# A change to a kernel

A Trainium2 kernel in Tile. Each change is traced through the code before it is run; then its result is given, and at the end why.

## The inputs

The reference program's inputs, by name, type and shape:

~~~text
x: float32 [6250, 64]
src: int32 [206250]
dst: int32 [206250]
edge_attr_16: float32 [206250, 16]
edge_attr_32: float32 [206250, 32]
L0_gnn_W1: float32 [80, 64]
L0_gnn_b1: float32 [64]
L0_gnn_Wres: float32 [64, 64]
L0_gnn_bres: float32 [64]
L1_gnn_Wq0: float32 [64, 64]
L1_gnn_bq0: float32 [64]
L1_gnn_Wk0: float32 [64, 64]
L1_gnn_bk0: float32 [64]
L1_gnn_Wv0: float32 [64, 64]
L1_gnn_bv0: float32 [64]
L1_gnn_We0: float32 [32, 64]
L1_gnn_Ws0: float32 [64, 64]
L1_gnn_bs0: float32 [64]
L1_gnn_Wq1: float32 [64, 64]
L1_gnn_bq1: float32 [64]
L1_gnn_Wk1: float32 [64, 64]
L1_gnn_bk1: float32 [64]
L1_gnn_Wv1: float32 [64, 64]
L1_gnn_bv1: float32 [64]
L1_gnn_We1: float32 [32, 64]
L1_gnn_Ws1: float32 [64, 64]
L1_gnn_bs1: float32 [64]
L1_gnn_Wq2: float32 [64, 64]
L1_gnn_bq2: float32 [64]
L1_gnn_Wk2: float32 [64, 64]
L1_gnn_bk2: float32 [64]
L1_gnn_Wv2: float32 [64, 64]
L1_gnn_bv2: float32 [64]
L1_gnn_We2: float32 [32, 64]
L1_gnn_Ws2: float32 [64, 64]
L1_gnn_bs2: float32 [64]
L1_gnn_prelu_a: float32 []
~~~

## The kernel

This version passes the check below. Parts that the changes do not touch are left out, as marked.

~~~python
from contextlib import ExitStack
import concourse.bass as bass
import concourse.tile as tile
from concourse import mybir
from concourse.masks import make_identity
from concourse._compat import with_exitstack
F32 = mybir.dt.float32
BF16 = mybir.dt.bfloat16
I32 = mybir.dt.int32
AF = mybir.ActivationFunctionType
OP = mybir.AluOpType
AX = mybir.AxisListType
PSUM = bass.MemoryType.PSUM
SP = mybir.EngineType.SP
P = 128
N, E, D = 6250, 206250, 64
NB = 49
NP = NB * P
CH = 512
NCH = 404
EP = NCH * CH
T = EP // P
BIG = 1.0e30
LAYERS = 3
HEADS = (2, 2, 1)
WT = 16
# ... lines 27 to 39 stand in the diff
NG = NCH // G
@with_exitstack
def gnn_kernel(ctx: ExitStack, tc: tile.TileContext, x, src_t, dst_t, dst_row, ea16, ea32, eaT16, eaT32, w, out):
    nc = tc.nc
    cp = ctx.enter_context(tc.tile_pool(name="const", bufs=1))
    dr = ctx.enter_context(tc.tile_pool(name="dram", bufs=1, space=bass.MemoryType.DRAM))
    ident = cp.tile([P, P], F32, name="ident")
    make_identity(nc, ident)
    w0 = cp.tile([D + 1, 2 * D], F32, name="w0")
    nc.sync.dma_start(w0[:D, :D], w["L0_gnn_W1"][:D, :])
    nc.sync.dma_start(w0[D:D + 1, :D], w["L0_gnn_b1"][None, :])
    nc.sync.dma_start(w0[:D, D:], w["L0_gnn_Wres"])
    nc.sync.dma_start(w0[D:D + 1, D:], w["L0_gnn_bres"][None, :])
    wl = []
    for l in range(LAYERS):
        t = cp.tile([D + 1, 4 * D], F32, name=f"wl{l}")
        for i, s in enumerate("qkvs"):
            nc.sync.dma_start(t[:D, i * D:(i + 1) * D], w[f"L1_gnn_W{s}{l}"])
            nc.sync.dma_start(t[D:D + 1, i * D:(i + 1) * D], w[f"L1_gnn_b{s}{l}"][None, :])
        wl.append(t)
    slope = cp.tile([P, 1], F32, name="slope")
# ... lines 61 to 101 stand in the diff
        nc.vector.tensor_scalar(sb, fall, -BIG, None, op0=OP.mult)
        nc.scalar.dma_start(starts.rearrange("(w e) -> w e", e=WE), sb)
    with tc.If(nc.values_load(nbad_i[0:1, 0:1], min_val=0, max_val=2 * EP) == 0) as fits:
        windows(tc, x, src_t, dst_t, eaT16, eaT32, w, out, ident, w0, wl, slope, lrow, starts, base_i, base)
    with fits.Else():
        general(tc, x, src_t, dst_t, dst_row, ea16, ea32, eaT16, eaT32, w, out, ident, w0, wl, slope)
@with_exitstack
def windows(ctx: ExitStack, tc, x, src_t, dst_t, eaT16, eaT32, w, out, ident, w0, wl, slope, lrow, starts, base_i,
            base):
# ... lines 111 to 121 stand in the diff
        f = cp.tile(shape, F32, name=name)
        nc.vector.tensor_copy(f, i)
# ... lines 124 to 129 stand in the diff
    nc.vector.memset(eps, 1e-5)
    hts = [cp.tile([D + 1, P], F32, name=f"ht{i}") for i in range(2)]
    for t in hts:
        nc.vector.memset(t[D:D + 1, :], 1.0)
    for l in range(LAYERS):
        nc.vector.tensor_scalar(wl[l][:, :D], wl[l][:, :D], float(D // HEADS[l]) ** -0.5, None, op0=OP.mult)
    none = cp.tile([P, 2 * D], F32, name="none")
    nc.gpsimd.memset(none, 0.0)
    for l in range(1, LAYERS + 1):
        nc.scalar.dma_start(kvt[l][N:NP, :], none[:NP - N, :])
        nc.scalar.dma_start(kvt[l][NP:, :], none)
    w0blk = cp.tile([P, 8 * D], F32, name="w0blk")
    nc.gpsimd.memset(w0blk, 0.0)
    for j in range(8):
# ... lines 144 to 166 stand in the diff
    new = cp.tile([P, NS], F32, name="new")
    whole = cp.tile([P, NS], F32, name="whole")
    def masks():
        nc.vector.memset(keep, -BIG)
        full = GROUPS.count(ST // WT)
        for h in range(2):
            nc.sync.dma_start(keep[h * ST:(h + 1) * ST, :full, :P],
                              starts[:full * ST * P].rearrange("(s r e) -> r s e", r=ST, e=P))
            for s in range(full, NS):
                n = GROUPS[s] * WT
                nc.sync.dma_start(keep[h * ST:h * ST + n, s, :P],
                                  starts[GW[s] * WE:GW[s] * WE + n * P].rearrange("(r e) -> r e", e=P))
        nc.vector.tensor_copy(new, keep[:, :, 0])
        nc.vector.memset(keep[:, :, 0:1], -BIG)
        zero = cp.tile([P, P], BF16, name="zero")
        nc.vector.memset(zero, 0.0)
        nc.vector.memset(head[:, :, 0:1], 0.0)
        nc.vector.memset(tail[:, :, P - 1:], 0.0)
        for s in range(NS):
            nc.vector.tensor_tensor_scan(head[:, s, 1:], zero[:, 1:], keep[:, s, 1:P], 0.0, op0=OP.add, op1=OP.min)
        for s in range(NS):
# ... lines 188 to 199 stand in the diff
        nc.scalar.copy(at(1), r)
        nc.vector.tensor_sub(at(2), r, at(1))
    def project(wp, mp, h, l, wi):
        pt = mp.tile([D, P], F32, name="pt", tag="m")
        nc.tensor.transpose(pt, h, ident)
        ht = hts[wi % 2]
        nc.scalar.copy(ht[:D, :], pt)
        po = mp.tile([P, 4 * D], F32, name="po", tag="m")
# ... lines 208 to 219 stand in the diff
        nc.sync.dma_start(xs, x.rearrange("(b p) f -> p b f", p=P))
        hn = pool.tile([P, NB, D], F32, name="hn")
        m = pool.tile([P, NB], F32, name="ln_m")
        nc.vector.tensor_reduce(m, xs, axis=AX.X, op=OP.add)
        nc.vector.tensor_scalar(m, m, 1.0 / D, None, op0=OP.mult)
        nc.vector.tensor_sub(hn, xs, m[:, :, None].to_broadcast([P, NB, D]))
        sq = pool.tile([P, NB, D], F32, name="ln_sq")
        nc.scalar.activation(sq, hn, AF.Square)
        v = pool.tile([P, NB], F32, name="ln_v")
        nc.vector.tensor_reduce(v, sq, axis=AX.X, op=OP.add)
        nc.vector.tensor_scalar(v, v, 1.0 / D, 1e-5, op0=OP.mult, op1=OP.add)
        nc.scalar.activation(v, v, AF.Sqrt)
# ... lines 232 to 240 stand in the diff
            for b in range(nb):
                nc.tensor.transpose(pt[:, b * P:(b + 1) * P], hn[:, b0 + b, :], ident)
            hT = wp.tile([D + 1, 4 * P], F32, name="hT")
            nc.gpsimd.memset(hT[D:D + 1, :], 1.0)
            nc.scalar.copy(hT[:D, :nb * P], pt[:, :nb * P])
# ... lines 246 to 254 stand in the diff
        win = None
        for wi in range(NW):
            if wi % 4 == 0:
                n = min(4, NW - wi)
                ea = gp.tile([P, 4, 2, P], F32, name="ea0")
                for j in range(8):
# ... lines 261 to 303 stand in the diff
            nc.vector.tensor_scalar(m, m, -1.0 / D, None, op0=OP.mult)
            h = wp.tile([P, D], F32, name="hc")
            nc.vector.tensor_scalar(h, x1, m[:, 0:1], None, op0=OP.add)
            sq = wp.tile([P, D], F32, name="sq")
            v = wp.tile([P, 1], F32, name="v0")
            nc.scalar.activation(sq, h, AF.Square)
            nc.vector.tensor_reduce(v, sq, axis=AX.X, op=OP.add)
            nc.scalar.activation(v, v, AF.Sqrt, bias=eps[:, 0:1], scale=1.0 / D)
            nc.vector.reciprocal(v, v)
            hn = wp.tile([P, D], F32, name="hn0")
            nc.vector.tensor_scalar(hn, h, v[:, 0:1], 0.0, op0=OP.mult, op1=OP.max)
            project(wp, mp, hn, 0, wi)
        masks()
    def attention(l, gp, ep, sp, wp, pp, mp):
        H = HEADS[l]
        R = H * ST
        F = D + H
        C = D // H
# ... lines 322 to 328 stand in the diff
                nc.gpsimd.indirect_dma_start(
                    out=t[:, j, :], out_offset=None, in_=kvt[l + 1][:, :],
                    in_offset=bass.IndirectOffsetOnAxis(ap=srci[:, 4 * c + j:4 * c + j + 1], axis=0))
# ... lines 332 to 346 stand in the diff
            if k == 0:
                if wi == GW[s]:
                    als[s] = sp.tile([P, H, ST], F32, name="al")
                    if GROUPS[s] * WT < ST:
                        nc.vector.memset(als[s], 0.0)
                if wi + 1 < NW:
                    load(wi + 1)
            if c + AHEAD < NCH:
# ... lines 355 to 368 stand in the diff
            nc.vector.tensor_reduce(als[s][:, :, t0:t0 + 4].rearrange("p h j -> p j h"),
                                    prod.rearrange("p j (h c) -> p j h c", h=H), axis=AX.X, op=OP.add)
        def rows(s):
            g = sm[s] = {}
            pa = mp.tile([P, P], F32, name="pa", tag="m")
            nc.tensor.transpose(pa[:R, :], als.pop(s).rearrange("p h t -> p (h t)"), ident)
            a = g["a"] = sp.tile([P, P], F32, name="a")
            nc.scalar.copy(a[:R, :], pa[:R, :])
            f = sp.tile([P, P], F32, name="f")
            nc.vector.tensor_tensor_scan(f[:R, :], keep[:R, s, :P], a[:R, :], -BIG, op0=OP.add, op1=OP.max)
            m = g["m"] = sp.tile([P, P], F32, name="m")
            nc.vector.tensor_tensor_scan(m[:R, ::-1], keep[:R, s, P:0:-1], f[:R, ::-1], -BIG, op0=OP.add, op1=OP.max)
        def chain(s):
            g = sm[s]
            m = g["m"]
            pr = mp.tile([1, 4, R], F32, name="pr", tag="m")
            for i, col in enumerate((m[:R, P - 1:], m[:R, 0:1], whole[:R, s:s + 1], new[:R, s:s + 1])):
                nc.tensor.transpose(pr[:, i, :], col, ident[:R, :R])
            r = sp.tile([1, 4, H, ST], F32, name="r")
            nc.scalar.copy(r.rearrange("o i h t -> o (i h t)"), pr.rearrange("o i r -> o (i r)"))
            b = sp.tile([1, 2, H, ST + 1], F32, name="b")
            x = sp.tile([1, 2, H, ST + 1], F32, name="x")
            y = sp.tile([1, 2, H, ST + 1], F32, name="y")
            nc.gpsimd.memset(b, -BIG)
            nc.gpsimd.memset(y[:, 1], -BIG)
            nc.vector.tensor_add(b[:, 0, :, 1:], r[:, 2], r[:, 3])
            nc.vector.tensor_add(b[:, 1, :, :ST - 1], r[:, 2, :, :ST - 1], r[:, 3, :, 1:])
# ... lines 396 to 402 stand in the diff
            carry = sp.tile([1, H, 1], F32, name="carry", bufs=3)
            nt = GROUPS[s] * WT
            nc.vector.tensor_copy(carry, y[:, 0, :, nt:nt + 1])
            back = sp.tile([1, H, ST], F32, name="back")
            for h in range(H):
                nc.vector.tensor_tensor_scan(back[:, h, ::-1], b[:, 1, h, ST - 1::-1], r[:, 1, h, ::-1], -BIG,
                                             op0=OP.add, op1=OP.max)
            nc.vector.tensor_add(y[:, 0, :, :ST], y[:, 0, :, :ST], r[:, 3])
            nc.vector.tensor_add(y[:, 1, :, :ST - 1], back[:, :, 1:], r[:, 3, :, 1:])
# ... lines 412 to 423 stand in the diff
            pc = mp.tile([P, 4], F32, name="pc", tag="m")
            for i in range(2):
                for h in range(H):
                    nc.tensor.matmul(pc[h * ST:(h + 1) * ST, i:i + 1], y[:, i, h, :ST], one[:, 0:1],
                                     start=True, stop=True)
            col = sp.tile([P, 4], F32, name="col")
            nc.scalar.copy(col[:R, :2], pc[:R, :2])
            nc.vector.scalar_tensor_tensor(m[:R, :], head[:R, s, :], col[:R, 0:1], m[:R, :], op0=OP.add, op1=OP.max)
            nc.vector.scalar_tensor_tensor(m[:R, :], tail[:R, s, :], col[:R, 1:2], m[:R, :], op0=OP.add, op1=OP.max)
            nc.vector.tensor_sub(a[:R, :], a[:R, :], m[:R, :])
            nc.scalar.activation(a[:R, :], a[:R, :], AF.Exp)
            pa = mp.tile([P, P], F32, name="pt_a", tag="m")
            nc.tensor.transpose(pa[:, :R], a[:R, :], ident[:R, :R])
            e = g["e"] = sp.tile([P, H, ST], F32, name="ex")
            nc.scalar.copy(e.rearrange("p h t -> p (h t)"), pa[:, :R])
            if s > 0:
                ps = mp.tile([P, 4], F32, name="ps", tag="m")
                nc.tensor.matmul(ps[:, :H], one, g["scale"].rearrange("o h x -> o (h x)"), start=True, stop=True)
                sc = g["sc"] = sp.tile([P, H, 1], F32, name="sc")
                nc.scalar.copy(sc.rearrange("p h x -> p (h x)"), ps[:, :H])
        def sums(c):
            wi, k = divmod(c, WC)
# ... lines 446 to 458 stand in the diff
            u = ep.tile([P, 4, F], F32, name="u")
            nc.scalar.copy(u[:, :, D:], e)
# ... lines 461 to 478 stand in the diff
            sc = g["sc"]
            nc.vector.tensor_mul(win[:, :D].rearrange("p (h c) -> p h c", h=H),
                                 old[:, :D].rearrange("p (h c) -> p h c", h=H), sc.to_broadcast([P, H, C]))
# ... lines 482 to 490 stand in the diff
            hn = wp.tile([P, D], F32, name="hn")
            for h in range(H):
                f = slice(h * C, (h + 1) * C)
                nc.vector.scalar_tensor_tensor(hn[:, f], win[:, f], z[:, h:h + 1], skip[:, 0, f],
                                               op0=OP.mult, op1=OP.add)
            if not final:
                neg = wp.tile([P, D], F32, name="neg")
                nc.vector.tensor_scalar(neg, hn, 0.0, slope[:, 0:1], op0=OP.min, op1=OP.mult)
                nc.vector.scalar_tensor_tensor(hn, hn, 0.0, neg, op0=OP.max, op1=OP.add)
                project(wp, mp, hn, l + 1, wi)
            else:
                nc.vector.tensor_add(hn, hn, skip[:, 1])
                nc.sync.dma_start(fin[bass.ds(first_node(wi), P), :], hn)
        steps = {}
        ready = []
        for s in range(NS):
            c = (GW[s] + GROUPS[s]) * WC - 1
            for i, step in enumerate((rows, chain, columns)):
                steps.setdefault(c + i, []).append((step, s))
            ready += [c + 3] * (GROUPS[s] * WC)
# ... lines 511 to 514 left out
        for c in range(NCH + 4):
            if c < NCH:
                scores(c)
            for step, s in steps.get(c, ()):
                step(s)
            n = 0
            while nxt < NCH and ready[nxt] <= c and (n < 1 or (n < 2 and nxt + LAG < c + 1) or c >= NCH):
                sums(nxt)
# ... lines 523 to 525 left out
    for l in range(LAYERS):
        with tc.tile_pool(name=f"g{l + 1}", bufs=2) as gp, tc.tile_pool(name=f"e{l + 1}", bufs=3) as ep, \
                tc.tile_pool(name=f"s{l + 1}", bufs=2) as sp, tc.tile_pool(name=f"w{l + 1}", bufs=2) as wp, \
                tc.tile_pool(name=f"p{l + 1}", bufs=2, space=PSUM) as pp, \
                tc.tile_pool(name=f"m{l + 1}", bufs=2, space=PSUM) as mp:
            attention(l, gp, ep, sp, wp, pp, mp)
    nc.sync.dma_start(out, fin[:N, :])
@with_exitstack
def general(ctx: ExitStack, tc, x, src_t, dst_t, dst_row, ea16, ea32, eaT16, eaT32, w, out, ident, w0, wl, slope):
    nc = tc.nc
    cp = ctx.enter_context(tc.tile_pool(name="gconst", bufs=1))
    dr = ctx.enter_context(tc.tile_pool(name="gdram", bufs=1, space=bass.MemoryType.DRAM))
    qs = dr.tile([EP, D], F32, name="qs")
    res0 = dr.tile([EP, D], F32, name="res0")
    res = dr.tile([EP, D + 2], F32, name="res")
    kvt = dr.tile([NP, 2 * D], F32, name="kvt")
    ns = dr.tile([EP, 1], F32, name="ns")
    es16 = dr.tile([16, EP], F32, name="es16")
    es32 = dr.tile([32, EP], F32, name="es32")
    order = dr.tile([EP, 2], I32, name="order")
    sel = cp.tile([P, D + 2], F32, name="sel")
    nc.vector.tensor_copy(sel[:, :D], ident[:, D:])
    nc.vector.tensor_copy(sel[:, D:D + 1], ident[:, 0:1])
    nc.vector.tensor_copy(sel[:, D + 1:D + 2], ident[:, 32:33])
    hsum = {1: cp.tile([D, P], F32, name="hsum1"), 2: cp.tile([D, P], F32, name="hsum2")}
# ... lines 551 to 555 left out
    w0e = cp.tile([16, D], F32, name="w0e")
    nc.sync.dma_start(w0e, w["L0_gnn_W1"][D:, :])
    wle = []
    for l in range(LAYERS):
        te = cp.tile([32, 2 * D], F32, name=f"wle{l}")
        for i in range(2):
            nc.sync.dma_start(te[:, i * D:(i + 1) * D], w[f"L1_gnn_We{l}"])
        wle.append(te)
    srci = cp.tile([P, T], I32, name="srci")
    nc.sync.dma_start(srci, src_t)
    xs = cp.tile([P, NB, D], F32, name="xs")
    nc.sync.dma_start(xs, x.rearrange("(b p) f -> p b f", p=P))
    deg = cp.tile([P, NB], F32, name="deg")
    starti = cp.tile([P, NB], I32, name="starti")
    flagi = cp.tile([P, NB], I32, name="flagi")
    endi = cp.tile([P, NB], I32, name="endi")
    with tc.tile_pool(name="hist", bufs=2) as hp, tc.tile_pool(name="hist1", bufs=1) as h1, \
            tc.tile_pool(name="histp", bufs=1, space=PSUM) as pp:
        io_i = h1.tile([P, P], I32, name="io_i")
        nc.gpsimd.iota(io_i, pattern=[[1, P]], base=0, channel_multiplier=0)
        io = h1.tile([P, P], BF16, name="io")
        nc.vector.tensor_copy(io, io_i)
        dsti = h1.tile([P, T], I32, name="dsti")
        nc.sync.dma_start(dsti, dst_t)
        nc.sync.dma_start(es16, eaT16)
        nc.sync.dma_start(es32, eaT32)
        lo_i = h1.tile([P, T], I32, name="lo_i")
        hi_i = h1.tile([P, T], I32, name="hi_i")
        lo = h1.tile([P, T], BF16, name="lo")
        hi = h1.tile([P, T], BF16, name="hi")
        nc.vector.tensor_single_scalar(hi_i, dsti, 7, op=OP.logical_shift_right)
        nc.vector.tensor_copy(hi, hi_i)
        nc.vector.tensor_single_scalar(lo_i, dsti, 127, op=OP.bitwise_and)
        nc.vector.tensor_copy(lo, lo_i)
        cnt = pp.tile([P, NB], F32, name="cnt")
        TB = 16
        for t0 in range(0, T, TB):
            ol = hp.tile([P, TB, P], BF16, name="ol")
            oh = hp.tile([P, TB, NB], BF16, name="oh")
            nc.vector.tensor_tensor(ol, io[:, None, :].to_broadcast([P, TB, P]),
                                    lo[:, t0:t0 + TB, None].to_broadcast([P, TB, P]), op=OP.is_equal)
            nc.vector.tensor_tensor(oh, io[:, None, :NB].to_broadcast([P, TB, NB]),
                                    hi[:, t0:t0 + TB, None].to_broadcast([P, TB, NB]), op=OP.is_equal)
            for t in range(TB):
                nc.tensor.matmul(cnt, ol[:, t, :], oh[:, t, :], start=(t0 + t == 0), stop=(t0 + t == T - 1))
# ... lines 601 to 603 left out
        nc.gpsimd.affine_select(out=upto, in_=upto, compare_op=OP.is_ge, fill=0.0, base=0,
# ... lines 605 to 607 left out
        pin = pp.tile([P, NB], F32, name="pin")
        nc.tensor.matmul(pin, upto, deg, start=True, stop=True)
        ptot = pp.tile([P, NB], F32, name="ptot")
# ... lines 611 to 614 left out
        nc.vector.tensor_tensor_scan(cum, ones[:, :NB], tot, 0.0, op0=OP.mult, op1=OP.add)
# ... lines 616 to 619 left out
        nc.vector.tensor_scalar(none, deg, 0.0, float(1 << 22), op0=OP.is_equal, op1=OP.mult)
        first = h1.tile([P, NB], F32, name="first")
        nc.vector.tensor_sub(first, incl, deg)
        last = h1.tile([P, NB], F32, name="last")
        nc.vector.tensor_scalar(last, incl, -1.0, None, op0=OP.add)
        nc.vector.tensor_scalar(last, last, 0.0, None, op0=OP.max)
        for pos, dest, plain in ((first, starti, flagi), (last, endi, None)):
            at = h1.tile([P, NB], F32, name="at", bufs=2)
            nc.vector.tensor_add(at, pos, none)
            ai = h1.tile([P, NB], I32, name="ai", bufs=2)
            nc.vector.tensor_copy(ai, at)
            if plain is not None:
                nc.vector.tensor_copy(plain, ai)
            a, b, c = (h1.tile([P, NB], I32, name=f"bits{k}", bufs=2) for k in range(3))
# ... lines 634 to 637 left out
            nc.vector.tensor_tensor(dest, a, c, op=OP.bitwise_or)
# ... lines 639 to 643 left out
        for g in range(NG):
            nc.sync.dma_start(qs[g * G * CH:(g + 1) * G * CH, :].rearrange("(p r) f -> p (r f)", p=P), zc)
        scatter(tc, ns, flagi, lambda b: zc[:, :1])
        falls = h1.tile([P, T], I32, name="falls")
        after = h1.tile([P, T], I32, name="after")
        nc.sync.dma_start(falls, dst_row[:EP].rearrange("(p t) -> p t", p=P))
        nc.sync.dma_start(after, dst_row[1:].rearrange("(p t) -> p t", p=P))
        fallen = h1.tile([P, T], F32, name="fallen")
        nc.vector.tensor_tensor(fallen, falls, after, op=OP.is_gt)
        nfall = h1.tile([P, 1], F32, name="nfall")
        nc.vector.tensor_reduce(nfall, fallen, axis=AX.X, op=OP.add)
        pfall = pp.tile([P, 1], F32, name="pfall")
        nc.tensor.matmul(pfall, ones, nfall, start=True, stop=True)
        unsorted = h1.tile([P, 1], I32, name="unsorted")
        nc.vector.tensor_copy(unsorted, pfall)
        with tc.If(nc.values_load(unsorted[0:1, 0:1], min_val=0, max_val=EP) > 0):
            sort_edges(tc, dsti, lo_i, hi_i, first, srci, ea16, ea32, es16, es32, order, ident)
    def layernorm_relu(pool, src, dest):
        m = pool.tile([P, NB], F32, name="ln_m")
        nc.vector.tensor_reduce(m, src, axis=AX.X, op=OP.add)
        nc.vector.tensor_scalar(m, m, 1.0 / D, None, op0=OP.mult)
# ... lines 665 to 668 left out
        nc.vector.tensor_reduce(v, sq, axis=AX.X, op=OP.add)
# ... lines 670 to 673 left out
        nc.vector.tensor_scalar(dest, dest, 0.0, None, op0=OP.max)
    def project(pool, psum, h, wt, width, dest):
        for b0 in range(0, NB, 4):
            nb = min(4, NB - b0)
# ... lines 678 to 683 left out
            for b in range(nb):
                po = psum.tile([P, 4 * D], F32, name="pr_o")
# ... lines 686 to 688 left out
    with tc.tile_pool(name="n0", bufs=1) as pool:
        ar = pool.tile([P, NB, 2 * D], F32, name="ar")
        with tc.tile_pool(name="n0p", bufs=2, space=PSUM) as psum:
# ... lines 692 to 706 left out
    for l in range(LAYERS):
        with tc.tile_pool(name=f"n{l + 1}", bufs=1) as pool:
            pr = pool.tile([P, NB, 4 * D], F32, name="pr")
            with tc.tile_pool(name=f"n{l + 1}p", bufs=2, space=PSUM) as psum:
# ... lines 711 to 715 left out
        with tc.tile_pool(name=f"m{l + 1}", bufs=1) as pool:
# ... lines 717 to 737 left out
def sort_edges(tc, dsti, lo_i, hi_i, first, srci, ea16, ea32, es16, es32, order, ident):
    nc = tc.nc
    U = 4
    with tc.tile_pool(name="s1", bufs=1) as sp1, tc.tile_pool(name="s2", bufs=2) as sp, \
            tc.tile_pool(name="s1p", bufs=1, space=PSUM) as pp:
# ... lines 743 to 754 left out
        with tc.For_i(0, T, U) as t0:
# ... lines 756 to 758 left out
            row = sp.tile([P, U, 2], I32, name="s_row")
# ... lines 760 to 762 left out
            for u in range(U):
# ... lines 764 to 777 left out
                pb = pp.tile([P, NB], F32, name="s_b")
                nc.tensor.matmul(pb, lo_is, free, start=True, stop=True)
                at = sp.tile([P, NB], F32, name="s_at")
                nc.vector.tensor_mul(at, is_hi, pb)
                base = sp.tile([P, 1], F32, name="s_base")
                nc.vector.tensor_reduce(base, at, axis=AX.X, op=OP.add)
                nc.vector.tensor_add(place[:, u:u + 1], base, rank)
                pn = pp.tile([P, NB], F32, name="s_n")
# ... lines 786 to 793 left out
        with tc.For_i(0, T, U) as t0:
            row = sp.tile([P, U, 2], I32, name="o_row")
            nc.sync.dma_start(row, order[bass.ds(t0 * P, U * P), :].rearrange("(t p) c -> p t c", p=P))
            nc.vector.tensor_copy(srci[:, bass.ds(t0, U)], row[:, :, 0])
            at = sp.tile([P, U], I32, name="o_at")
# ... lines 799 to 834 left out
def edges0(tc, qs, ns, eaT, res0, we, ident):
    nc = tc.nc
    with tc.tile_pool(name="g0", bufs=2) as gp, tc.tile_pool(name="e0", bufs=3) as ep, \
            tc.tile_pool(name="e0p", bufs=2, space=PSUM) as pp:
        loaded, st = {}, {}
        def load(g):
            ea = gp.tile([16, G * CH], F32, name="ea0")
            nc.sync.dma_start(ea, eaT[:, g * G * CH:(g + 1) * G * CH])
            q = gp.tile([P, G, 4 * D], F32, name="q0")
            nc.sync.dma_start(q, qs[g * G * CH:(g + 1) * G * CH, :].rearrange("(c p j) f -> p c (j f)", p=P, j=4))
            loaded[g] = ea, q
        def front(c):
            if c % G == 0 and c // G + 1 < NG:
                load(c // G + 1)
            ea, q = loaded[c // G]
            k = c % G
            cs = slice(k * CH, (k + 1) * CH)
            nb = st["nb", c]
# ... lines 853 to 856 left out
            pq = pp.tile([D, CH], F32, name="pq0")
# ... lines 858 to 862 left out
            msg = ep.tile([D, CH], F32, name="msg")
# ... lines 864 to 867 left out
        def back(c):
            acc = ep.tile([D, CH], F32, name="acc0")
            nc.vector.tensor_tensor_scan(acc, st.pop(("nb", c)), st.pop(("msg", c)),
                                         0.0 if c == 0 else st["acc", c - 1][:, CH - 1:CH],
                                         op0=OP.mult, op1=OP.add)
            st["acc", c] = acc
            po = pp.tile([P, 4 * D], F32, name="po0")
# ... lines 875 to 887 left out
def edges(tc, qs, ns, kvt, srci, eaT, res, we, hsum, sel, ident):
    nc = tc.nc
    with tc.tile_pool(name="g", bufs=2) as gp, tc.tile_pool(name="e", bufs=3) as ep, \
            tc.tile_pool(name="ep3", bufs=3, space=PSUM) as pp3, tc.tile_pool(name="ep2", bufs=2, space=PSUM) as pp2, \
            tc.tile_pool(name="ep1", bufs=1, space=PSUM) as pp1:
        loaded, kvg, st = {}, {}, {}
        def load(g):
            ea = gp.tile([32, G * CH], F32, name="ea")
# ... lines 896 to 906 left out
        def front(c):
# ... lines 908 to 911 left out
            ea, q = loaded[c // G]
            k = c % G
            cs = slice(k * CH, (k + 1) * CH)
            nb = st.pop(("nb", c))
            if c + 2 < NCH:
                st["nb", c + 2] = flags(nc, ep, ns, c + 2, P)
            kv = kvg.pop(c)
            pq = pp2.tile([D, CH], F32, name="pq")
# ... lines 920 to 949 left out
        def back(c):
            z, pkv = st.pop(("z", c)), st.pop(("kv", c))
            nc.vector.tensor_mul(z[D:, 1, :], z[D:, 1, :], pkv[D:, :])
            acc = ep.tile([P, CH], F32, name="acc")
# ... lines 954 to 957 left out
            po = pp1.tile([P, 4 * (D + 2)], F32, name="po")
# ... lines 959 to 979 left out
def kernel(**inputs):
# ... lines 981 to 998 left out
    ea = [padded(inputs["edge_attr_16"], EP), padded(inputs["edge_attr_32"], EP)]
    ea16, ea32 = given("ea16", ea[0]), given("ea32", ea[1])
    eaT16, eaT32 = given("eaT16", ea[0].T), given("eaT32", ea[1].T)
# ... lines 1002 to 1007 left out
~~~

## The check

Each version is built for the chip and then run in the instruction-level simulator with its race detector on. The run must end, and the outputs must be finite and agree with the reference within bounds. A version can fail by a data race, a semaphore race, a deadlock, NaN or inf, wrong values, a read of memory that it has not written, or a refusal by the build. The simulator fills memory that was never written with NaN and refuses most reads of bytes that still belong to an earlier tile. Tile gives a tile its slot at its first write; tiles of one tag take their slots in the order in which the code first writes them, while other ready work may be reordered; a deadlock over slots is found when the kernel is built. The race detector takes semaphore waits and drains, with what follows from them, as order. Queue order serves between TensorE's matmuls and transposes, except in the row-tile case below; on another engine it does not order a compute instruction's write after an earlier compute instruction's read, whatever the distance. It also counts as data races, when nothing orders them, two engines on one PSUM bank and 32-partition quadrant, reads included; two matmuls from different row tiles of one tiling mode into one bank and quadrant; and two Pool instructions in which different Q7 cores both read or both write the same 16 partitions, the cores being counted from each operand's start partition. A wait on an engine's compute instruction covers its earlier compute instructions. Most reads of SBUF or PSUM bytes last written under another tensor's name are refused, padding included.

## Change 1, to the kernel above

~~~diff
--- before.py
+++ after.py
@@ -27,13 +27,13 @@
 WE = WT * P
 NW = T // WT
 WC = WT // 4
+CN = 32
 NR = NP + P
 ST = 64
 GROUPS = [4] * 24 + [2, 1, 1, 1]
 GW = [sum(GROUPS[:s]) for s in range(len(GROUPS))]
 NS = len(GROUPS)
 assert sum(GROUPS) == NW and max(GROUPS) * WT == ST
-QW = 96 + D
 LAG = 18
 AHEAD = 4
 G = 4
@@ -61,41 +61,47 @@
     nc.sync.dma_start(slope, w["L1_gnn_prelu_a"][None, :].to_broadcast([P, 1]))
     lrow = dr.tile([EP], BF16, name="lrow")
     starts = dr.tile([EP], BF16, name="starts")
-    base_i = cp.tile([1, NW], I32, name="base_i")
-    base = cp.tile([P, NW], F32, name="base")
+    base_i = cp.tile([1, NW, WC], I32, name="base_i")
+    base = cp.tile([P, NW, WC], F32, name="base")
     with tc.tile_pool(name="chk", bufs=1) as p, tc.tile_pool(name="chkp", bufs=1, space=PSUM) as pp:
         cur = p.tile([NW, WE], I32, name="cur")
         nc.sync.dma_start(cur, dst_row[1:].rearrange("(w e) -> w e", e=WE))
         prev = p.tile([NW, WE], I32, name="prev")
         nc.scalar.dma_start(prev, dst_row[:EP].rearrange("(w e) -> w e", e=WE))
-        ends = p.tile([NW, 2], F32, name="ends")
         after = p.tile([NW, 1], I32, name="after")
         nc.sync.dma_start(after[:NW - 1, :], dst_row[1:].rearrange("(w e) -> w e", e=WE)[1:, 0:1])
         nc.sync.dma_start(after[NW - 1:, :], dst_row[EP:][:, None])
-        nc.vector.tensor_copy(ends[:, 0:1], cur[:, 0:1])
-        nc.vector.tensor_copy(ends[:, 1:2], after)
+        ends = p.tile([NW, WC + 1], F32, name="ends")
+        nc.vector.tensor_copy(ends[:, :WC], cur.rearrange("w (c e) -> w c e", e=CH)[:, :, 0])
+        nc.vector.tensor_copy(ends[:, WC:], after)
         nc.vector.memset(ends[0:1, 0:1], 0.0)
-        bad = p.tile([NW, 2], F32, name="bad")
+        bad = p.tile([NW, WC + 2], F32, name="bad")
         fall = p.tile([NW, WE], F32, name="fall")
         nc.vector.tensor_tensor(fall, prev, cur, op=OP.is_gt)
-        nc.vector.tensor_reduce(bad[:, 0:1], fall, axis=AX.X, op=OP.add)
-        span = p.tile([NW, 1], F32, name="span")
-        nc.vector.tensor_sub(span, ends[:, 1:2], ends[:, 0:1])
-        nc.vector.tensor_single_scalar(bad[:, 1:2], span, float(P - 1), op=OP.is_gt)
+        nc.vector.tensor_reduce(bad[:, WC + 1:], fall, axis=AX.X, op=OP.add)
+        span = p.tile([NW, WC + 1], F32, name="span")
+        nc.vector.tensor_sub(span[:, :WC], ends[:, 1:], ends[:, :WC])
+        nc.vector.tensor_sub(span[:, WC:], ends[:, WC:], ends[:, 0:1])
+        nc.vector.tensor_single_scalar(bad[:, :WC], span[:, :WC], float(CN - 1), op=OP.is_gt)
+        nc.vector.tensor_single_scalar(bad[:, WC:WC + 1], span[:, WC:], float(P - 1), op=OP.is_gt)
         ones = p.tile([NW, P], F32, name="ones")
         nc.vector.memset(ones, 1.0)
-        pb = pp.tile([P, NW], F32, name="pb")
-        nc.tensor.matmul(pb, ends[:, 0:1].to_broadcast([NW, P]), ident[:NW, :NW], start=True, stop=True)
-        nc.vector.tensor_copy(base, pb)
-        nc.vector.tensor_copy(base_i, pb[0:1, :])
-        pbad = pp.tile([P, 2], F32, name="pbad")
+        pb = pp.tile([P, WC, NW], F32, name="pb")
+        for c in range(WC):
+            nc.tensor.matmul(pb[:, c, :], ends[:, c:c + 1].to_broadcast([NW, P]), ident[:NW, :NW],
+                             start=True, stop=True)
+        nc.vector.tensor_copy(base, pb.rearrange("p c w -> p w c"))
+        nc.vector.tensor_copy(base_i, base[0:1])
+        pbad = pp.tile([P, WC + 2], F32, name="pbad")
         nc.tensor.matmul(pbad, ones, bad, start=True, stop=True)
         nbad = p.tile([1, 1], F32, name="nbad")
         nc.vector.tensor_reduce(nbad, pbad[0:1, :], axis=AX.X, op=OP.add)
         nbad_i = cp.tile([1, 1], I32, name="nbad_i")
         nc.vector.tensor_copy(nbad_i, nbad)
         lb = p.tile([NW, WE], BF16, name="lb")
-        nc.vector.tensor_scalar(lb, cur, ends[:, 0:1], None, op0=OP.subtract)
+        for c in range(WC):
+            nc.vector.tensor_scalar(lb[:, c * CH:(c + 1) * CH], cur[:, c * CH:(c + 1) * CH], ends[:, c:c + 1], None,
+                                    op0=OP.subtract)
         nc.sync.dma_start(lrow.rearrange("(w e) -> w e", e=WE), lb)
         sb = p.tile([NW, WE], BF16, name="sb")
         nc.vector.tensor_tensor(fall, prev, cur, op=OP.not_equal)
@@ -111,11 +117,13 @@
     nc = tc.nc
     cp = ctx.enter_context(tc.tile_pool(name="wconst", bufs=1))
     dr = ctx.enter_context(tc.tile_pool(name="wdram", bufs=1, space=bass.MemoryType.DRAM))
-    qt = [dr.tile([NR, QW + D if l == 0 else QW], F32, name=f"qt{l}") for l in range(LAYERS + 1)]
+    qt = [dr.tile([NR, 3, D], BF16, name=f"qt{l}") for l in range(LAYERS + 1)]
+    st = [dr.tile([NR, 2 * D if l == 0 else D], F32, name=f"st{l}") for l in range(LAYERS + 1)]
     kvt = [None] + [dr.tile([NR, 2 * D], F32, name=f"kvt{l}") for l in range(1, LAYERS + 1)]
     x1t = dr.tile([NR, D], F32, name="x1t")
     fin = dr.tile([NR, D], F32, name="fin")
-    ohd = dr.tile([NW, P, WE], BF16, name="ohd")
+    ohd = dr.tile([NW, 3 * CN, WE], BF16, name="ohd")
+    ead = dr.tile([NW, P, WC, P], F32, name="ead")
     def iota(shape, name, pattern, mult):
         i = cp.tile(shape, I32, name=f"{name}_i")
         nc.gpsimd.iota(i, pattern=pattern, base=0, channel_multiplier=mult)
@@ -124,6 +132,9 @@
         return f
     row = iota([P, P], "row", [[1, P]], 0)
     pidx = iota([P, 1], "pidx", [[0, 1]], 1)
+    pmod = cp.tile([P, 1], F32, name="pmod")
+    for c in range(WC):
+        nc.vector.tensor_copy(pmod[c * CN:(c + 1) * CN, :], pidx[:CN, :])
     one = cp.tile([1, P], F32, name="one")
     nc.vector.memset(one, 1.0)
     eps = cp.tile([P, 1], F32, name="eps")
@@ -144,23 +155,30 @@
         nc.scalar.dma_start(w0blk[j * 16:(j + 1) * 16, j * D:(j + 1) * D], w["L0_gnn_W1"][D:, :])
     wblk = []
     for l in range(LAYERS):
-        t = cp.tile([P, 8 * D], F32, name=f"wblk{l}")
+        t = cp.tile([P, 4 * D], F32, name=f"wblk{l}")
         nc.gpsimd.memset(t, 0.0)
         for j in range(4):
-            for i in range(2):
-                nc.scalar.dma_start(t[j * 32:(j + 1) * 32, (2 * j + i) * D:(2 * j + i + 1) * D], w[f"L1_gnn_We{l}"])
+            nc.scalar.dma_start(t[j * 32:(j + 1) * 32, j * D:(j + 1) * D], w[f"L1_gnn_We{l}"])
         wblk.append(t)
     srci = cp.tile([P, T], I32, name="srci")
     nc.sync.dma_start(srci, src_t)
     dl = cp.tile([P, NW, WT], F32, name="dl")
     step = cp.tile([P, NW], F32, name="step")
     last = cp.tile([P, NW], F32, name="last")
-    nc.vector.tensor_sub(step[:, :NW - 1], base[:, 1:], base[:, :NW - 1])
+    nc.vector.tensor_sub(step[:, :NW - 1], base[:, 1:, 0], base[:, :NW - 1, 0])
     nc.vector.tensor_scalar(last[:, :NW - 1], step[:, :NW - 1], pidx[:, 0:1], None, op0=OP.is_equal)
+    slot = cp.tile([P, NW], F32, name="slot")
+    for c in range(WC):
+        r = slice(c * CN, (c + 1) * CN)
+        nc.vector.tensor_sub(slot[r, :], base[r, :, c], base[r, :, 0])
+    nc.vector.tensor_scalar(slot, slot, pmod[:, 0:1], None, op0=OP.add)
     with tc.tile_pool(name="dsti", bufs=1) as p:
         dsti = p.tile([P, NW, WT], I32, name="dsti")
         nc.sync.dma_start(dsti, dst_t.rearrange("p (w t) -> p w t", t=WT))
-        nc.vector.tensor_tensor(dl, dsti, base[:, :, None].to_broadcast([P, NW, WT]), op=OP.subtract)
+        for c in range(WC):
+            t = slice(c * 4, (c + 1) * 4)
+            nc.vector.tensor_tensor(dl[:, :, t], dsti[:, :, t], base[:, :, c:c + 1].to_broadcast([P, NW, 4]),
+                                    op=OP.subtract)
     keep = cp.tile([P, NS, P + 1], BF16, name="keep")
     head = cp.tile([P, NS, P], BF16, name="head")
     tail = cp.tile([P, NS, P], BF16, name="tail")
@@ -188,12 +206,12 @@
             nc.vector.tensor_tensor_scan(tail[:, s, P - 2::-1], zero[:, 1:], keep[:, s, P - 1:0:-1], 0.0,
                                          op0=OP.add, op1=OP.min)
         nc.vector.tensor_copy(whole, head[:, :, P - 1])
-    def first_node(wi):
-        return nc.values_load(base_i[0:1, wi:wi + 1], engines=(SP,), min_val=0, max_val=NP,
+    def first_node(wi, c=0):
+        return nc.values_load(base_i[0:1, wi, c:c + 1], engines=(SP,), min_val=0, max_val=NP,
                               skip_runtime_bounds_check_because="a node")
     def parts(wp, q, dest):
         k = len(q.shape) - 1
-        at = lambda i: dest[(slice(None),) * k + (slice(i * D, (i + 1) * D),)]
+        at = lambda i: dest[(slice(None),) * k + (i,)]
         nc.scalar.copy(at(0), q)
         r = wp.tile(list(q.shape), F32, name="r_part")
         nc.vector.tensor_sub(r, q, at(0))
@@ -208,12 +226,31 @@
         nc.tensor.matmul(po, ht, wl[l], start=True, stop=True)
         kv = wp.tile([P, 2 * D], F32, name="kv_n")
         nc.scalar.copy(kv, po[:, D:3 * D])
-        q = wp.tile([P, QW], F32, name="q_n")
-        parts(wp, po[:, :D], q[:, :96].bitcast(BF16))
-        nc.scalar.copy(q[:, 96:], po[:, 3 * D:])
+        q = wp.tile([P, 3, D], BF16, name="q_n")
+        parts(wp, po[:, :D], q)
+        skip = wp.tile([P, D], F32, name="skip_n")
+        nc.scalar.copy(skip, po[:, 3 * D:])
         at = first_node(wi)
         nc.sync.dma_start(kvt[l + 1][bass.ds(at, P), :], kv)
-        nc.sync.dma_start(qt[l + 1][bass.ds(at, P), :], q)
+        nc.sync.dma_start(qt[l + 1][bass.ds(at, P)], q)
+        nc.sync.dma_start(st[l + 1][bass.ds(at, P), :], skip)
+    def load_q(pool, l, wi):
+        q = pool.tile([3 * CN, WC, D], BF16, name="q")
+        for c in range(WC):
+            at = first_node(wi, c)
+            for i in range(3):
+                nc.sync.dma_start(q[i * CN:(i + 1) * CN, c, :], qt[l][bass.ds(at, CN), i, :])
+        return q
+    def nodes(wp, mp, acc, wi, F):
+        s = wp.tile([P, F], F32, name="sums")
+        nc.scalar.copy(s, acc)
+        of = wp.tile([P, P], F32, name="of")
+        nc.vector.tensor_scalar(of, row, slot[:, wi:wi + 1], None, op0=OP.is_equal)
+        pn = mp.tile([P, F], F32, name="pn", tag="m")
+        nc.tensor.matmul(pn, of, s, start=True, stop=True)
+        win = wp.tile([P, F], F32, name="win", bufs=3)
+        nc.scalar.copy(win, pn)
+        return win
     with tc.tile_pool(name="n0", bufs=1) as pool, tc.tile_pool(name="n0w", bufs=2) as wp, \
             tc.tile_pool(name="n0p", bufs=2, space=PSUM) as psum:
         xs = pool.tile([P, NB, D], F32, name="xs")
@@ -232,9 +269,11 @@
         nc.vector.reciprocal(v, v)
         nc.vector.tensor_mul(hn, hn, v[:, :, None].to_broadcast([P, NB, D]))
         nc.vector.tensor_scalar(hn, hn, 0.0, None, op0=OP.max)
-        rows = pool.tile([P, NB + 1, QW + D], F32, name="rows")
+        rows = pool.tile([P, NB + 1, 2 * D], F32, name="rows")
         nc.gpsimd.memset(rows[:, NB, :], 0.0)
-        nc.gpsimd.tensor_copy(rows[:, :NB, QW:], xs)
+        nc.gpsimd.tensor_copy(rows[:, :NB, D:], xs)
+        q = pool.tile([P, NB + 1, 3, D], BF16, name="q0")
+        nc.gpsimd.memset(q[:, NB], 0.0)
         for b0 in range(0, NB, 4):
             nb = min(4, NB - b0)
             pt = psum.tile([D, 4 * P], F32, name="pr_t")
@@ -246,9 +285,10 @@
             po = psum.tile([P, 4, 2 * D], F32, name="pr_o")
             for b in range(nb):
                 nc.tensor.matmul(po[:, b, :], hT[:, b * P:(b + 1) * P], w0, start=True, stop=True)
-            parts(wp, po[:, :nb, :D], rows[:, b0:b0 + nb, :96].bitcast(BF16))
-            nc.vector.tensor_copy(rows[:, b0:b0 + nb, 96:QW], po[:, :nb, D:])
-        nc.sync.dma_start(qt[0].rearrange("(b p) f -> p b f", p=P), rows)
+            parts(wp, po[:, :nb, :D], q[:, b0:b0 + nb])
+            nc.vector.tensor_copy(rows[:, b0:b0 + nb, :D], po[:, :nb, D:])
+        nc.sync.dma_start(qt[0].rearrange("(b p) i f -> p b i f", p=P), q)
+        nc.scalar.dma_start(st[0].rearrange("(b p) f -> p b f", p=P), rows)
     with tc.tile_pool(name="g0", bufs=2) as gp, tc.tile_pool(name="e0", bufs=3) as ep, \
             tc.tile_pool(name="w0p", bufs=2) as wp, tc.tile_pool(name="e0p", bufs=2, space=PSUM) as pp, \
             tc.tile_pool(name="m0p", bufs=2, space=PSUM) as mp:
@@ -261,43 +301,52 @@
                     nc.sync.dma_start(
                         ea[j * 16:(j + 1) * 16, :n],
                         eaT16[:, wi * WE:(wi + n) * WE].rearrange("k (w u j e) -> k w u j e", u=2, j=8, e=P)[:, :, :, j])
-            lb = gp.tile([P, WE], BF16, name="lb0")
-            nc.sync.dma_start(lb, lrow[None, wi * WE:(wi + 1) * WE].to_broadcast([P, WE]))
-            q = gp.tile([P, QW + D], F32, name="q0")
-            nc.sync.dma_start(q, qt[0][bass.ds(first_node(wi), P), :])
-            qb = q[:, :96].bitcast(BF16)
-            ohT = gp.tile([P, WE], BF16, name="ohT0")
-            nc.vector.tensor_scalar(ohT, lb, pidx[:, 0:1], None, op0=OP.is_equal)
+            for j in range(4):
+                nc.scalar.dma_start(
+                    ead[wi, j * 32:(j + 1) * 32],
+                    eaT32[:, wi * WE:(wi + 1) * WE].rearrange("k (c j e) -> k c j e", j=4, e=P)[:, :, j])
+            lb = gp.tile([3 * CN, WE], BF16, name="lb0")
+            nc.sync.dma_start(lb, lrow[None, wi * WE:(wi + 1) * WE].to_broadcast([3 * CN, WE]))
+            q = load_q(gp, 0, wi)
+            rx = gp.tile([P, 2 * D], F32, name="rx")
+            nc.sync.dma_start(rx, st[0][bass.ds(first_node(wi), P), :])
+            ohT = gp.tile([3 * CN, WE], BF16, name="ohT0")
+            nc.vector.tensor_scalar(ohT, lb, pmod[:3 * CN, 0:1], None, op0=OP.is_equal)
             nc.scalar.dma_start(ohd[wi], ohT)
             acc = pp.tile([P, D + 1], F32, name="acc0")
+            late = None
             for u in range(2):
                 pm = pp.tile([P, 8 * D], F32, name="pm")
                 nc.tensor.matmul(pm, ea[:, wi % 4, u, :], w0blk, start=True, stop=False)
                 for j in range(8):
                     t = u * 8 + j
-                    for s in range(3):
-                        nc.tensor.matmul(pm[:, j * D:(j + 1) * D], ohT[:, t * P:(t + 1) * P], qb[:, s * D:(s + 1) * D],
-                                         start=False, stop=(j == 7 and s == 2))
+                    nc.tensor.matmul(pm[:, j * D:(j + 1) * D], ohT[:, t * P:(t + 1) * P], q[:, t // 4, :],
+                                     start=False, stop=(j == 7))
                 msg = ep.tile([P, 8, D + 1], F32, name="msg")
                 nc.gpsimd.memset(msg[:, :, D:], 1.0)
                 nc.scalar.activation(msg[:, :, :D], pm.rearrange("p (j f) -> p j f", f=D), AF.Relu)
-                oh = ep.tile([P, 8, P], F32, name="oh0")
+                oh = ep.tile([P, 8, CN], F32, name="oh0")
+                nc.vector.tensor_tensor(oh, row[:, None, :CN].to_broadcast([P, 8, CN]),
+                                        dl[:, wi, u * 8:(u + 1) * 8, None].to_broadcast([P, 8, CN]), op=OP.is_equal)
+                if u == 1:
+                    if wi > 0:
+                        nc.tensor.matmul(acc[0:1, :], last[:, wi - 1:wi], win, start=False, stop=False)
+                    nc.tensor.matmul(acc[:CN, :], *late, start=False, stop=True)
                 for j in range(8):
-                    nc.vector.tensor_scalar(oh[:, j, :], row, dl[:, wi, u * 8 + j:u * 8 + j + 1], None, op0=OP.is_equal)
-                for j in range(8):
-                    if wi > 0 and u == 1 and j == 7:
-                        nc.tensor.matmul(acc[0:1, :], last[:, wi - 1:wi], win, start=False, stop=False)
-                    nc.tensor.matmul(acc, oh[:, j, :], msg[:, j, :], start=(u == 0 and j == 0),
-                                     stop=(u == 1 and j == 7))
-            win = wp.tile([P, D + 1], F32, name="win0", bufs=3)
-            nc.scalar.copy(win, acc)
+                    if u == 0 and j == 3:
+                        late = oh[:, j, :], msg[:, j, :]
+                        continue
+                    c = 2 * u + j // 4
+                    nc.tensor.matmul(acc[c * CN:(c + 1) * CN, :], oh[:, j, :], msg[:, j, :], start=(j % 4 == 0),
+                                     stop=(j % 4 == 3))
+            win = nodes(wp, mp, acc, wi, D + 1)
             c = wp.tile([P, 1], F32, name="cnt")
             nc.vector.tensor_scalar(c, win[:, D:], 1.0, None, op0=OP.max)
             nc.vector.reciprocal(c, c)
             h = wp.tile([P, D], F32, name="h0")
-            nc.vector.scalar_tensor_tensor(h, win[:, :D], c[:, 0:1], q[:, 96:QW], op0=OP.mult, op1=OP.add)
+            nc.vector.scalar_tensor_tensor(h, win[:, :D], c[:, 0:1], rx[:, :D], op0=OP.mult, op1=OP.add)
             x1 = wp.tile([P, D], F32, name="x1")
-            nc.vector.scalar_tensor_tensor(x1, h, 0.0, q[:, QW:], op0=OP.max, op1=OP.add)
+            nc.vector.scalar_tensor_tensor(x1, h, 0.0, rx[:, D:], op0=OP.max, op1=OP.add)
             nc.sync.dma_start(x1t[bass.ds(first_node(wi), P), :], x1)
             m = wp.tile([P, 1], F32, name="m0")
             nc.vector.tensor_reduce(m, x1, axis=AX.X, op=OP.add)
@@ -322,7 +371,7 @@
         final = l == LAYERS - 1
         group_of = [s for s in range(NS) for _ in range(GROUPS[s])]
         kvs, loaded, als, sm = {}, {}, {}, {}
-        st = {"carry": None, "win": None}
+        state = {"carry": None, "win": None}
         def fetch(c):
             t = ep.tile([P, 4, 2 * D], F32, name="kv", bufs=LAG + AHEAD + 2)
             for j in range(4):
@@ -332,15 +381,10 @@
             kvs[c] = t
         def load(wi):
             ea = gp.tile([P, WC, P], F32, name="ea")
-            for j in range(4):
-                nc.sync.dma_start(
-                    ea[j * 32:(j + 1) * 32],
-                    eaT32[:, wi * WE:(wi + 1) * WE].rearrange("k (c j e) -> k c j e", j=4, e=P)[:, :, j])
-            ohT = gp.tile([P, WE], BF16, name="ohT")
+            nc.sync.dma_start(ea, ead[wi])
+            ohT = gp.tile([3 * CN, WE], BF16, name="ohT")
             nc.sync.dma_start(ohT, ohd[wi])
-            q = gp.tile([P, 96], F32, name="q")
-            nc.sync.dma_start(q, qt[l + 1][bass.ds(first_node(wi), P), :96])
-            loaded[wi] = ea, ohT, q[:, :].bitcast(BF16)
+            loaded[wi] = ea, ohT, load_q(gp, l + 1, wi)
         def scores(c):
             wi, k = divmod(c, WC)
             s = group_of[wi]
@@ -355,14 +399,14 @@
                 fetch(c + AHEAD)
             ea, ohT, q = loaded[wi]
             kv = kvs[c]
-            pe = pp.tile([P, 4, 2 * D], F32, name="pe")
+            pe = pp.tile([P, 4, D], F32, name="pe")
             nc.tensor.matmul(pe.rearrange("p j f -> p (j f)"), ea[:, k, :], wblk[l], start=True, stop=True)
             pq = pp.tile([P, 4, D], F32, name="pq")
             for j in range(4):
-                for i in range(3):
-                    nc.tensor.matmul(pq[:, j, :], ohT[:, (4 * k + j) * P:(4 * k + j + 1) * P], q[:, i * D:(i + 1) * D],
-                                     start=(i == 0), stop=(i == 2))
-            nc.vector.tensor_add(kv, kv, pe)
+                nc.tensor.matmul(pq[:, j, :], ohT[:, (4 * k + j) * P:(4 * k + j + 1) * P], q[:, k, :],
+                                 start=True, stop=True)
+            both = kv.rearrange("p j (i f) -> p j i f", i=2)
+            nc.vector.tensor_add(both, both, pe[:, :, None, :].to_broadcast([P, 4, 2, D]))
             prod = ep.tile([P, 4, D], F32, name="prod")
             nc.vector.tensor_mul(prod, kv[:, :, :D], pq)
             t0 = 4 * (c - GW[s] * WC)
@@ -396,7 +440,7 @@
             if s == 0:
                 nc.vector.memset(x[:, 0, :, 0:1], -BIG)
             else:
-                nc.vector.tensor_copy(x[:, 0, :, 0:1], st["carry"])
+                nc.vector.tensor_copy(x[:, 0, :, 0:1], state["carry"])
             nc.vector.tensor_copy(x[:, 0, :, 1:], r[:, 0])
             flat = lambda t, n: t[:, n].rearrange("o h t -> o (h t)")
             nc.vector.tensor_tensor_scan(flat(y, 0), flat(b, 0), flat(x, 0), -BIG, op0=OP.add, op1=OP.max)
@@ -412,12 +456,12 @@
             if s > 0:
                 d = sp.tile([1, H, 1], F32, name="d")
                 nc.vector.tensor_tensor(d, back[:, :, 0:1], y[:, 0, :, 0:1], op=OP.max)
-                nc.vector.tensor_sub(d, st["carry"], d)
+                nc.vector.tensor_sub(d, state["carry"], d)
                 nc.vector.tensor_scalar(d, d, 0.0, None, op0=OP.min)
                 nc.scalar.activation(d, d, AF.Exp)
                 g["scale"] = d
             g["y"] = y
-            st["carry"] = carry
+            state["carry"] = carry
         def columns(s):
             g = sm[s]
             y, a, m = g["y"], g["a"], g["m"]
@@ -446,13 +490,13 @@
             s = group_of[wi]
             g = sm[s]
             if k == 0:
-                st["acc"] = pp.tile([P, F], F32, name="acc")
-                skip = st["skip"] = wp.tile([P, 2, D], F32, name="skip", bufs=3)
+                state["acc"] = pp.tile([P, F], F32, name="acc")
+                skip = state["skip"] = wp.tile([P, 2, D], F32, name="skip", bufs=3)
                 at = first_node(wi)
-                nc.sync.dma_start(skip[:, 0], qt[l + 1][bass.ds(at, P), 96:])
+                nc.sync.dma_start(skip[:, 0], st[l + 1][bass.ds(at, P), :])
                 if final:
                     nc.sync.dma_start(skip[:, 1], x1t[bass.ds(at, P), :])
-            acc = st["acc"]
+            acc = state["acc"]
             kv = kvs.pop(c)
             t0 = 4 * (c - GW[s] * WC)
             e = g["e"][:, :, t0:t0 + 4].rearrange("p h j -> p j h")
@@ -461,18 +505,22 @@
             nc.vector.tensor_mul(u[:, :, :D].rearrange("p j (h c) -> p j h c", h=H),
                                  kv[:, :, D:].rearrange("p j (h c) -> p j h c", h=H),
                                  e[:, :, :, None].to_broadcast([P, 4, H, C]))
-            oh = ep.tile([P, 4, P], F32, name="oh")
+            oh = ep.tile([P, 4, CN], F32, name="oh")
+            nc.vector.tensor_tensor(oh, row[:, None, :CN].to_broadcast([P, 4, CN]),
+                                    dl[:, wi, 4 * k:4 * k + 4, None].to_broadcast([P, 4, CN]), op=OP.is_equal)
+            if k == 1:
+                if wi > 0:
+                    nc.tensor.matmul(acc[0:1, :], last[:, wi - 1:wi], carried(wi, s, g), start=False, stop=False)
+                nc.tensor.matmul(acc[:CN, :], *state["late"], start=False, stop=True)
             for j in range(4):
-                nc.vector.tensor_scalar(oh[:, j, :], row, dl[:, wi, 4 * k + j:4 * k + j + 1], None, op0=OP.is_equal)
-            for j in range(4):
-                if wi > 0 and k == WC - 1 and j == 3:
-                    nc.tensor.matmul(acc[0:1, :], last[:, wi - 1:wi], carried(wi, s, g), start=False, stop=False)
-                nc.tensor.matmul(acc, oh[:, j, :], u[:, j, :], start=(k == 0 and j == 0),
-                                 stop=(k == WC - 1 and j == 3))
+                if k == 0 and j == 3:
+                    state["late"] = oh[:, j, :], u[:, j, :]
+                    continue
+                nc.tensor.matmul(acc[k * CN:(k + 1) * CN, :], oh[:, j, :], u[:, j, :], start=(j == 0), stop=(j == 3))
             if k == WC - 1:
                 done(wi)
         def carried(wi, s, g):
-            old = st["win"]
+            old = state["win"]
             if wi > GW[s]:
                 return old
             win = wp.tile([P, F], F32, name="wins")
@@ -482,9 +530,8 @@
             nc.vector.tensor_mul(win[:, D:], old[:, D:], sc.rearrange("p h x -> p (h x)"))
             return win
         def done(wi):
-            acc, skip = st["acc"], st["skip"]
-            win = st["win"] = wp.tile([P, F], F32, name="win", bufs=3)
-            nc.scalar.copy(win, acc)
+            acc, skip = state["acc"], state["skip"]
+            win = state["win"] = nodes(wp, mp, acc, wi, F)
             z = wp.tile([P, H], F32, name="z")
             nc.vector.tensor_scalar(z, win[:, D:], 1e-16, None, op0=OP.add)
             nc.vector.reciprocal(z, z)
~~~

### Trace

1. The diff, hunk by hunk.
   - Constants: `CN = 32` is new and `QW` goes.
   - Check block: `base`/`base_i` become [.., NW, WC], `ends` and `span` get WC+1 columns, `bad` gets WC+2, `pb` is [P, WC, NW], and `lb` is taken per chunk.
   - DRAM: `qt` becomes BF16 [NR, 3, D]. `st` and `ead` are new. `ohd` has 96 rows.
   - Constants in SBUF: `pmod` and `slot` are new, `wblk` is halved, and `dl` is per chunk.
   - Helpers: `first_node(wi, c)`, `parts`, `project`, `load_q` and `nodes` (PSUM tag "m").
   - Node stage: `rows` and `q0`.
   - Layer 0: `rx`, K=96 query matmuls, and `acc` written by quadrant with `late`.
   - Attention: `st` dict renamed `state`, loads from `ead`, `pe` halved, `acc` by quadrant, `nodes` in `done`.

2. Check block. WE = 2048 and CH = 512, so `cur.rearrange(...)[:, :, 0]` is [101, 4] and matches `ends[:, :WC]`; `ends[:, WC:]` gets `after`. `bad` columns 0-3, 4 and 5 each have one writer, and `pbad` is 6 wide. `pb` takes 4·101·4 = 1616 bytes, inside one 2 KiB bank. Its four `start=True` matmuls clear bits but not data, and none accumulates afterwards, so all columns survive. `base_i` copies `base[0:1]`, [1, NW, WC] on both sides.

3. Does every edge fit 32 rows? For sorted edges, chunk c holds destinations from ends[c] to at most ends[c+1], and a span above 31 makes `nbad` nonzero, which selects `general`. In windows mode `lb` and `dl` are therefore 0..31, exact in BF16. Window 0 uses base 0 through the memset. Input that misses the tighter limit takes the other branch, still a full computation.

4. `pmod` copies partitions 0-31 to starts 0, 32, 64, 96: one input, quadrant starts, all 128 rows written. `slot[r, :]` subtracts two operands on the same partitions, then adds `pmod`. Row 32c+r holds base_c - base_0 + r. It can reach 93+31 = 124, inside `row`'s 0..127. Is a sum lost? No: the chunk check keeps each span within 31, so base_c - base_0 is at most 93 and every slot is within 127.

5. `parts`: in `project`, k = 1 and `dest[:, i]` is [P, D]. In the node stage k = 2 and `dest[:, :, i]` is [P, nb, D]. BF16 is written to SBUF only. `q0` has blocks 0..48 written by `parts` (the last trip is b0=48, nb=1) and block 49 by memset; `rows` likewise. 50·128 = 6400 = NR, so `qt[0]` and `st[0]` are full. Space: 19200 + 25600 = 44800 bytes, equal to the old 50·224·4.

6. `load_q` in layer 0: 12 DMAs fill partitions 0-31, 32-63, 64-95 for each c, so q[:96, c, :] is complete. `at` ≤ 6272, and at+32 stays below 6400. The matmul has K=96 with `ohT` row r testing lb == r%32, so it adds the three parts of the right node. The tile positions start at row 0. K=96 exceeds a 64-row tile, so it runs in the full row tile like the K=128 `ea` matmul into the same bank; queue order serves.

7. `load_q` in later layers: `project` writes rows base(wi)..+127 only, while chunk 3 may read base(wi,3)+31. Could a row be unwritten? In a middle window base(wi,3) ≤ base(wi+1), and the next window writes 128 rows from base(wi+1); successive bases differ by at most 127, leaving no gap. The last window has no successor. It starts at edge 204800 and has 1450 real edges, near 44 nodes at the mean of 33 edges each, so its base is near 6206 and it writes to about 6333. Chunk 3 starts at edge 206336, all padding, whose destination comes from lines left out. If it is N = 6250 the read ends at 6281; if it is 6271, at 6302. Both are covered.

8. `acc` in layer 0. u=0: j=0..2 write quadrant 0 with start at j=0; j=3 is saved in `late`. j=4..7 write quadrant 1 with start at j=4. Does this clear group 0? The Trainium skill (PSUM page) says `first_mm` clears the bank only on the quadrants the output touches, so group 0 stays open safely. u=1: the carry into acc[0:1] adds, since quadrant 0's bits are set; then `late` closes with stop. Quadrants 2 and 3 follow. All have K=128, so no different row tiles meet. Output starts 0/32/64/96 are the column positions the Trainium skill (TensorE page) allows.

9. `late` lifetime: `oh` and `msg` have three slots, and the saved pair is read during the next u. In attention, k=0's pair is read at k=1, the next `sums`, before a third allocation. No slot cycle.

10. Carry: `last` selects partition base(wi)-base(wi-1) in node coordinates; `win` now comes from `nodes` in those same coordinates. `pn` = ofᵀ·sums adds a node split over two chunks. At k=1 `carried` finds `state["win"]` from `done(wi-1)`, and `g["sc"]` from `columns`, since `ready` is c+3 against columns at c+2. `last` column NW-1 is unwritten and unread.

11. PSUM in attention: `pe`, `pq`, `acc` at two each plus "m" at two is 8 banks. `pn` is copied out at once and depends only on earlier "m" users, so its slot comes free. In layer 0 the count is 6.

12. `both` against `pe[:, :, None, :]`: three free dims 4, 2, 64, with one PSUM input on VectorE, which is legal. Adding the same We product to k and v matches the old duplicated blocks. `wblk` is memset, then four diagonal blocks.

13. `ead[wi, 32j:32j+32]` is [32, 4, 128], the same shape as its source slice; four j fill 128 partitions. It is filled for all wi in layer 0 and read from layer 1 on, a tracked DRAM tile. `ohd[wi]` is 96 rows on both sides. Does the name `st` clash? Attention now uses `state`, so `st[l + 1]` is the outer list; rows at..at+127 were written by the same window in the previous layer.

14. DMA order: WAW over overlapping node ranges in `qt` and `st` has the same form as `kvt`, inside tracked tiles. More `values_load` registers are used on SP; the printed lines show no limit, and each value is used right after its load. SBUF: `oh` falls from 2048 to 512 bytes per slot, against small additions `of`, `sums`, `slot`.

15. Weighing: no step found a fault. The riskiest new access is the overhanging read `qt[l][bass.ds(at, CN), i, :]` in the last window, closed by the 128-row write from that window's own base. Next comes the open group in quadrant 0, closed by the per-quadrant clear. The forecast is that the version passes, with some doubt left on the hidden padding value and the extra registers.

Verdict before the run: it passes the check (chance of passing: 82 in 100).

### Result

The version deadlocked.

~~~text
DeadlockException: Deadlock detected!
Tile u_37118 (needed by I-37119, InstTensorCopy from kernel.py::504) is waiting for a slot of tag 'u' (without tag= or offset=, a tile's tag is its name) of pool 'e1' (bufs=3); all of that tag's slots are held by u_37039, u_37066, u_37109.
Tile oh_37121 (needed by I-37122, InstTensorTensor from kernel.py::509) is waiting for a slot of tag 'oh' (without tag= or offset=, a tile's tag is its name) of pool 'e1' (bufs=3); all of that tag's slots are held by oh_37042, oh_37069, oh_37112.
Tile of_37210 (needed by I-37211, InstTensorScalarPtr from kernel.py::248) is waiting for a slot of tag 'of' (without tag= or offset=, a tile's tag is its name) of pool 'w1' (bufs=2); all of that tag's slots are held by of_36986, of_37129.
Tile pn_36988 (needed by I-36989, InstMatmult from kernel.py::250) is waiting for a slot of tag 'm' of pool 'm1' (bufs=2); all of that tag's slots are held by ps_36971, pt_a_36967.
Tile ex_36969 (needed by I-36970, InstTensorCopy from kernel.py::482) is waiting for a slot of tag 'ex' (without tag= or offset=, a tile's tag is its name) of pool 's1' (bufs=2); all of that tag's slots are held by ex_36496, ex_36760.
Tile sc_36973 (needed by I-36974, InstTensorCopy from kernel.py::487) is waiting for a slot of tag 'sc' (without tag= or offset=, a tile's tag is its name) of pool 's1' (bufs=2); all of that tag's slots are held by sc_36500, sc_36764.
Tile skip_37247 (needed by I-37251, InstDMACopy from kernel.py::496) is waiting for a slot of tag 'skip' (without tag= or offset=, a tile's tag is its name) of pool 'w1' (bufs=3); all of that tag's slots are held by skip_36838, skip_37034, skip_37166.
Tile ea_37748 (needed by I-37749, InstDMACopy from kernel.py::384) is waiting for a slot of tag 'ea' (without tag= or offset=, a tile's tag is its name) of pool 'g2' (bufs=2); all of that tag's slots are held by ea_37541, ea_37623.
[cut]
~~~

## Trying a fix

The message, cut at its end, shows both slots of tag 'm' held by `pt_a_36967` and `ps_36971`, whose copies wait for `ex` and `sc`, while `pn_36988` waits for 'm'. The numbering fits the short last groups: `columns(26)` at c=401 wants the slots of group 24, whose `ex` serves sums 384 to 391 and whose `sc` is read at 385. That carry needs the window from `done(95)`, at sum 383, later than `columns(26)` in the code. Previously `win` was copied straight from `acc`; now `nodes` puts `pn` in tag 'm', behind the two held tiles, closing the cycle. The repair must let both copies proceed without group 24's sums. PSUM is full at eight banks, so a third `ex` and `sc` slot is the place; all layers share these lines.

~~~diff
--- before.py
+++ after.py
@@ -479,10 +479,10 @@
             pa = mp.tile([P, P], F32, name="pt_a", tag="m")
             nc.tensor.transpose(pa[:, :R], a[:R, :], ident[:R, :R])
-            e = g["e"] = sp.tile([P, H, ST], F32, name="ex")
+            e = g["e"] = sp.tile([P, H, ST], F32, name="ex", bufs=3)
             nc.scalar.copy(e.rearrange("p h t -> p (h t)"), pa[:, :R])
             if s > 0:
                 ps = mp.tile([P, 4], F32, name="ps", tag="m")
                 nc.tensor.matmul(ps[:, :H], one, g["scale"].rearrange("o h x -> o (h x)"), start=True, stop=True)
-                sc = g["sc"] = sp.tile([P, H, 1], F32, name="sc")
+                sc = g["sc"] = sp.tile([P, H, 1], F32, name="sc", bufs=3)
                 nc.scalar.copy(sc.rearrange("p h x -> p (h x)"), ps[:, :H])
         def sums(c):
~~~

With three slots, `columns(26)` needs only group 23's tiles: `sc` was last read at sum 369, and `ex` at sum 383, whose carry uses `pn` from c=397, ahead in tag 'm'. `columns(27)` at c=405 needs group 24, whose sums all stand earlier in the code. The added space is about 512 bytes per partition plus a small padded tile. A value fault or race hidden behind the build failure remains the main risk. Chance of passing: 82 in 100.

The patched version passed the check.

The run confirms that the slot cycle is gone and that no second fault shows in the check; the patched version was not run on a chip. The patch cures the fault, adds no order, and gives up only SBUF. "The repair must let both copies proceed" is too strong: by the code, a third slot for `sc` or for `ex` alone would leave `pn` one "m" slot. No run tested either edit alone.

## Why change 1 failed

The stated rule decides: tiles of one tag are first written in code order, so `pn` cannot go ahead of an earlier "m" tile, and such a tile is freed only once its copy has a destination slot. Before the change, `nc.scalar.copy(win, acc)` needed no "m" slot, so the carried sums could advance and free `ex` and `sc` even while `pt_a` and `ps` waited.

On a chip. The build stops while the instructions are being ordered, so no program exists and nothing reaches a chip.

The trace in hindsight. Step 11 is false: "`pn` is copied out at once and depends only on earlier "m" users, so its slot comes free." It assumed that the earlier users always leave, without following `pt_a` and `ps` to the tiles their copies write. Step 9's "No slot cycle" looked at `oh`, `msg` and `u` alone, and step 10 checked only that `g["sc"]` is written early enough, not how many stay live.

Running `steps` and `ready` for the tail of `GROUPS` would have shown it: `columns` for groups 24, 25 and 26 at c = 393, 397 and 401, against the first sum of group 24 at c = 402. At 397 `sc` of group 23 is already free, its only read being in `sums(369)`, so `ps` leaves and `pn` passes; at 401 neither `pt_a` nor `ps` can leave. The times of the sums assume that the left-out lines 511 to 514 and 523 to 525 start `nxt` at 0 and advance `nxt` and `n` by one at each sum. In the patched version `columns(26)` reuses the slots of group 23, whose last sum needs no "m" tile written after `columns(26)`.

To carry over. When a change puts a new PSUM tile of a shared tag into a loop-carried path, follow every other user of that tag to the slot its evacuation copy needs, and count live tiles where groups are shortest against the lag.
